# A change to a kernel

A Trainium2 kernel in Tile. Each change is traced through the code before it is run; then its result is given, and at the end why.

## The inputs

The reference program's inputs, by name, type and shape:

~~~text
x: float32 [4, 56, 56, 96]
L0_conv_norm_w: float32 [96]
L0_conv_norm_b: float32 [96]
L0_conv_in_w: float32 [384, 96]
L0_conv_out_w: float32 [96, 192]
L0_conv_ssm_dtw: float32 [4, 192, 12]
L0_conv_ssm_dtb: float32 [4, 192]
L0_conv_ssm_xw: float32 [4, 44, 192]
L0_conv_ssm_Alog: float32 [4, 192, 16]
L0_conv_ssm_D: float32 [4, 192]
L0_conv_dir_w: float32 [4]
L0_conv_norm2_w: float32 [96]
L0_conv_norm2_b: float32 [96]
L0_conv_ffn_w1: float32 [384, 96]
L0_conv_ffn_b1: float32 [384]
L0_conv_ffn_w2: float32 [96, 384]
L0_conv_ffn_b2: float32 [96]
L1_conv_dw_w: float32 [96, 1, 3, 3]
L1_conv_dw_b: float32 [96]
L1_conv_bn1_g: float32 [96]
L1_conv_bn1_b: float32 [96]
L1_conv_bn1_m: float32 [96]
L1_conv_bn1_v: float32 [96]
L1_conv_pw_w: float32 [96, 96]
L1_conv_pw_b: float32 [96]
L1_conv_bn2_g: float32 [96]
L1_conv_bn2_b: float32 [96]
L1_conv_bn2_m: float32 [96]
L1_conv_bn2_v: float32 [96]
L1_conv_ln_g: float32 [96]
L1_conv_ln_b: float32 [96]
L1_conv_in_proj_w: float32 [384, 96]
L1_conv_conv_w: float32 [192, 1, 3, 3]
L1_conv_conv_b: float32 [192]
L1_conv_x_proj_w: float32 [4, 38, 192]
L1_conv_dt_w: float32 [4, 192, 6]
L1_conv_dt_b: float32 [4, 192]
L1_conv_A_logs: float32 [768, 16]
L1_conv_Ds: float32 [768]
L1_conv_out_norm_g: float32 [192]
L1_conv_out_norm_b: float32 [192]
L1_conv_out_proj_w: float32 [96, 192]
L1_conv_fus_w: float32 [96, 192]
L1_conv_fus_b: float32 [96]
L1_conv_fus_ln_g: float32 [96]
L1_conv_fus_ln_b: float32 [96]
L2_attn_Wqkv: float32 [96, 288]
L2_attn_bqkv: float32 [288]
L2_attn_Wff: float32 [96, 96]
L2_attn_bff: float32 [96]
L2_ffn_W1: float32 [384, 96]
L2_ffn_b1: float32 [384]
L2_ffn_W2: float32 [96, 384]
L2_ffn_b2: float32 [96]
L3_attn_Wqkv: float32 [96, 288]
L3_attn_bqkv: float32 [288]
L3_attn_Wff: float32 [96, 96]
L3_attn_bff: float32 [96]
L3_ffn_W1: float32 [384, 96]
L3_ffn_b1: float32 [384]
L3_ffn_W2: float32 [96, 384]
L3_ffn_b2: float32 [96]
~~~

## The kernel

This version passes the check below. Parts that the changes do not touch are left out, as marked.

~~~python
from contextlib import ExitStack
from itertools import chain
import numpy as np
import concourse.bass as bass
import concourse.tile as tile
from concourse import mybir
from concourse._compat import with_exitstack
from concourse.masks import make_identity
F32 = mybir.dt.float32
F16 = mybir.dt.float16
BF16 = mybir.dt.bfloat16
F8 = mybir.dt.float8e5
# ... lines 13 to 16 left out
HS = 56
L = HS * HS
C = 96
DI = 192
NS = 16
NE = 2
NG = 3
NQ = 4
NT = 112
CW = 448
CR = CW // HS
NCW = L // CW
# ... lines 29 to 39 stand in the diff
    def __init__(self, rows):
        self.rows, self.parts, self.at, self.n = rows, [], {}, 0
    def add(self, name, a):
        a = np.asarray(a)
        a = a.reshape(a.shape[0], -1)
        if a.shape[0] < self.rows:
            a = np.concatenate([a, np.zeros((self.rows - a.shape[0], a.shape[1]), a.dtype)], 0)
        self.at[name] = (self.n, a.shape[1])
        self.parts.append(a)
        self.n += a.shape[1]
# ... lines 50 to 54 left out
def lay_out(i):
    i = {k: np.asarray(v) for k, v in i.items()}
    c96, c128, w96, w128, q96, q128 = Cols(C), Cols(128), Cols(C), Cols(128), Cols(C), Cols(128)
    p0, p1 = "L0_conv_", "L1_conv_"
    for n in ("norm_w", "norm_b", "norm2_w", "norm2_b", "ffn_b2"):
        c96.add("0" + n, i[p0 + n][:, None])
    for n in (
        "dw_b bn1_g bn1_b bn1_m bn1_v pw_b bn2_g bn2_b bn2_m bn2_v ln_g ln_b fus_b fus_ln_g fus_ln_b"
    ).split():
        c96.add("1" + n, i[p1 + n][:, None])
    c96.add("1dw_w", i[p1 + "dw_w"].reshape(C, 9))
# ... lines 66 to 70 left out
    scan = (
        (i[p0 + "ssm_xw"], i[p0 + "ssm_dtw"], i[p0 + "ssm_dtb"], i[p0 + "ssm_Alog"], i[p0 + "ssm_D"]),
        (
            i[p1 + "x_proj_w"],
            i[p1 + "dt_w"],
            i[p1 + "dt_b"],
# ... lines 77 to 80 left out
    wd = np.zeros((2, 4, 128, WD), np.float32)
    for l, (xw, dw, db, al, dd) in enumerate(scan):
        r = RANK[l]
        for k in range(4):
# ... lines 85 to 89 left out
            wt = np.zeros((128, C), np.float32)
            for e in range(NE):
                wt[64 * e + 32 : 64 * e + 32 + r] = dw[k].T[:, C * e : C * e + C]
            bias = np.zeros((128, NE), np.float32)
# ... lines 94 to 119 left out
    for l in "23":
        w96.add(l + "qkv", i[f"L{l}_attn_Wqkv"])
        w96.add(l + "ff", i[f"L{l}_attn_Wff"])
        q96.add(l + "w1", i[f"L{l}_ffn_W1"].T)
        q128.add(l + "w2", i[f"L{l}_ffn_W2"].T.reshape(3, 128, C).transpose(1, 0, 2))
    bqkv = np.stack([i[f"L{l}_attn_bqkv"] for l in "23"])
    cols = {"c96": c96, "c128": c128, "w96": w96, "w128": w128, "q96": q96, "q128": q128}
    arrays = {"x": np.ascontiguousarray(i["x"]).reshape(NB, L, C), "bqkv": bqkv, "wd": wd}
    arrays.update({k: v.array() for k, v in cols.items()})
    return arrays, {k: v.at for k, v in cols.items()}
class Net:
    def __init__(self, ctx, tc, aps, at, out):
        self.tc, self.nc, self.aps, self.at, self.out = tc, tc.nc, aps, at, out
        pool = lambda name, **kw: ctx.enter_context(tc.tile_pool(name=name, **kw))
        self.const = pool("const", bufs=1)
        self.big = pool("big", bufs=1)
        self.psum = pool("psum", bufs=1, space=bass.MemoryType.PSUM)
        self.dram = pool("dram", bufs=1, space=bass.MemoryType.DRAM)
        self.setup()
        self.dg = None
        self.U = [self.big.tile([C, L], F32, name=f"U{e}") for e in range(NE)]
        self.Y = [self.big.tile([C, L], F32, name=f"Y{e}") for e in range(NE)]
        self.sp = pool("scan", bufs=2)
        self.wp = pool("work", bufs=2)
        d = lambda name, *shape: [self.dram.tile(list(shape), F32, name=f"{name}{i}") for i in range(NB)]
# ... lines 145 to 151 stand in the diff
        a, n = self.at[group][name]
        return self.tiles[group][:, a : a + n]
    def fold(self, name, w, g=None):
        nc = self.nc
        n = w.shape[1]
        o = self.const.tile([C, n], F32, name=name)
        if g is not None:
            nc.vector.tensor_scalar_mul(o, w, g)
            w = o
        ps = self.ps()
        nc.tensor.matmul(ps[:C, :n], self.avg96, w, start=True, stop=True)
        nc.vector.tensor_tensor(o, w, ps[:C, :n], ALU.subtract)
        return o
    def fold_bias(self, name, w, b, extra=None):
        nc = self.nc
        o = self.const.tile([128, 3], F32, name=name)
        ps = self.ps()
        for m in range(3):
            nc.tensor.matmul(ps[:, m : m + 1], w[:, 128 * m : 128 * m + 128], b, start=True, stop=True)
        if extra is None:
# ... lines 172 to 175 left out
    def small(self, name, rows, cols, *terms):
        nc = self.nc
        o = self.const.tile([rows, cols], F32, name=name)
        ps = self.ps()
# ... lines 180 to 183 left out
    def setup(self):
        nc, tc, const = self.nc, self.tc, self.const
        par = self.par
        self.tiles = {}
# ... lines 188 to 194 left out
        self.ident = const.tile([128, 128], F32, name="ident")
# ... lines 196 to 204 left out
        self.avg96 = const.tile([C, C], F32, name="avg96")
        nc.vector.memset(self.avg96, 1.0 / C)
        self.cen96 = const.tile([C, C], F32, name="cen96")
        nc.vector.tensor_tensor(self.cen96, self.ident[:C, :C], self.avg96, ALU.subtract)
        self.avg192 = const.tile([128, 1], F32, name="avg192")
# ... lines 210 to 216 left out
        self.eps = {}
        for e in (1e-5, 1e-6):
            self.eps[e] = const.tile([128, 1], F32, name=f"eps{int(1e6 * e + 0.5)}")
# ... lines 220 to 239 left out
        self.cscale = const.tile([128, 4], F32, name="cscale")
        nc.vector.memset(self.cscale, 1.0)
        nc.vector.tensor_copy(self.cscale[:NS], w[:NS])
        self.skip = []
# ... lines 244 to 256 left out
        for n, bias in (("bn1", "1dw_b"), ("bn2", "1pw_b")):
# ... lines 258 to 261 left out
            nc.vector.tensor_tensor(s, s, par("c96", f"1{n}_g"), ALU.mult)
            nc.vector.tensor_tensor(t, par("c96", bias), par("c96", f"1{n}_m"), ALU.subtract)
            nc.vector.tensor_tensor(t, t, s, ALU.mult)
            nc.vector.tensor_tensor(t, t, par("c96", f"1{n}_b"), ALU.add)
            bn[n] = (s, t)
        self.bn1 = bn["bn1"]
        self.w1q = const.tile([C, 2, 3, 128], F8, name="w1q")
        self.w2q = const.tile([128, 2, 3, C], F8, name="w2q")
        self.b1q = const.tile([128, 2, 3], F32, name="b1q")
        self.b2q = const.tile([C, 2], F32, name="b2q")
        with tc.tile_pool(name="stage", bufs=1) as st:
# ... lines 273 to 280 left out
                nc.vector.tensor_copy(t, par("c128", l + "b1"), saturate=False)
                nc.vector.tensor_copy(self.b1q[:, n, :], t)
                t = st.tile([C, 1], F8, name="b2s")
                nc.vector.tensor_copy(t, par("c96", l + "b2"), saturate=False)
# ... lines 285 to 288 left out
            c96 = lambda n: par("c96", n)
# ... lines 290 to 301 left out
            for n, l in enumerate("23"):
                f = st.tile([C, 3 * C], F32, name="qkvf")
                w = par("w96", l + "qkv")
                ps = self.ps()
                nc.tensor.matmul(ps[:C, : 3 * C], self.avg96, w, start=True, stop=True)
                nc.vector.tensor_tensor(self.qkv[:C, n], w, ps[:C, : 3 * C], ALU.subtract)
                ps = self.ps()
                nc.tensor.transpose(ps[:C, :C], self.qkv[:C, n, :C], self.ident[:C, :C])
                nc.vector.tensor_copy(self.wqt[:, n], ps[:C, :C])
                nc.vector.tensor_copy(self.wff[:, n], par("w96", l + "ff"))
            s2, t2 = bn["bn2"]
            t = st.tile([C, C], F32, name="pws")
            nc.vector.tensor_scalar_mul(t, par("w96", "1pw"), s2)
            self.wc = self.small("wc", C, C, (t, par("w96", "1fa")))
            self.bf = self.small("bf", C, 1, (par("w96", "1fa"), t2))
            nc.vector.tensor_tensor(self.bf, self.bf, c96("1fus_b"), ALU.add)
            out = par("w96", "1out")
            self.wyg, self.wyb = [], []
            for n, s in (("a", slice(0, 128)), ("b", slice(128, DI))):
                rows = s.stop - s.start
                y = self.small("wy" + n, rows, C, (out[:, s], par("w96", "1fb")))
                for l, p in ((self.wyg, "1g"), (self.wyb, "1b")):
                    t = const.tile([rows, C], F32, name="w" + p + n)
                    nc.vector.tensor_scalar_mul(t, y, par("c128", p + n)[:rows])
                    l.append(t)
# ... lines 327 to 406 stand in the diff
        return ps
    def scans(self):
        nc, sp = self.nc, self.sp
        chunks = []
        for l in range(2):
            for i in range(NB):
                for n, (orient, rev) in enumerate(ORDER):
                    for step in range(NCS):
                        ch = Step()
                        ch.l, ch.i, ch.orient, ch.rev, ch.step = l, i, orient, rev, step
                        ch.k = 2 * orient + rev if l == 0 else orient + 2 * rev
                        ch.c = NCS - 1 - step if rev else step
# ... lines 419 to 440 stand in the diff
            b = self.spread_b(ch, q)
            v = sp.tile([128, NG, CS], F32, name="v", bufs=3)
            ahead = NQ * e + q not in OWN
            if ahead:
                nc.gpsimd.tensor_tensor(v[:, 2], ch.du[e][:, 2], ch.cb[q][:, 1], ALU.mult)
            return b, v, ahead
        nxt = begin(0)
        das = [decay(0, g) for g in range(NG)]
# ... lines 449 to 480 stand in the diff
                if g == 2 and ch.step < NCS - 1:
# ... lines 482 to 497 stand in the diff
            self.y = self.psum.tile([128, 512], F32, tag="y", name="y", bufs=1)[:, :CS]
        for n, g in enumerate((0, 1, 2, 2)):
            nc.tensor.matmul(
                self.y[32 * n : 32 * n + 32], self.four, hc[:, g], start=q == 0 or n == 3, stop=n == 3,
# ... lines 502 to 524 stand in the diff
        blocks = [slice(q * NT, (q + 1) * NT) for q in range(4)]
# ... lines 526 to 560 stand in the diff
        return t
    def diagonals(self, *weights):
        t = self.wp.tile([128, 9, 192], F32, name="dg", bufs=1)
        out, n = [], 0
        for w in weights:
            p = w.shape[0]
# ... lines 567 to 572 stand in the diff
    def conv(self, diag, win, lo, *parts):
        taps = [4, 0, 1, 2, 3, 5, 6, 7, 8]
        for n, tap in enumerate(taps):
            dy, dx = tap // 3 - 1, tap % 3 - 1
            x0, x1 = max(0, -dx), min(HS, HS - dx)
            for ps, r0, rows in parts:
                o = ps.rearrange("p (a b) -> p a b", b=HS)
                a, e = max(r0, -dy), min(r0 + rows, HS - dy)
                self.nc.tensor.matmul(
# ... lines 582 to 589 stand in the diff
        self.nc.sync.dma_start(
# ... lines 591 to 617 stand in the diff
        w2 = par("w128", "0w2").rearrange("p (m c) -> p m c", m=3)
        def part(c):
            s = slice(c * CW, (c + 1) * CW)
# ... lines 621 to 774 stand in the diff
                    return
# ... lines 776 to 809 stand in the diff
        else:
            nc.vector.tensor_tensor(self.g, self.g, ps, ALU.add)
    def attention(self, n):
        nc = self.nc
        m = C + 1
        def step(rows, *terms):
            ps = self.ps()[:rows, :C]
            nc.tensor.matmul(ps, *terms, start=True, stop=True)
# ... lines 818 to 872 stand in the diff
    shape, dtype = inputs["x"].shape, inputs["x"].dtype
    data, at = lay_out(inputs)
    nc = _bacc.Bacc("TRN2", target_bir_lowering=False, num_devices=1)
    arrays, aps = {}, {}
    for name, a in data.items():
        arrays[f"in_{name}_dram"] = a
        aps[name] = nc.dram_tensor(
            f"in_{name}_dram", a.shape, mybir.dt.from_np(a.dtype), kind="ExternalInput"
        ).ap()
    out = nc.dram_tensor("out_0_dram", (NB, L, C), mybir.dt.from_np(dtype), kind="ExternalOutput").ap()
    with tile.TileContext(nc) as tc:
        tile_net(tc, aps, at, out)
    r = _run(nc, [arrays], core_ids=[0])
    return r.results[0]["out_0_dram"].reshape(shape)
~~~

## The check

Each version is built for the chip and then run in the instruction-level simulator with its race detector on. The run must end, and the outputs must be finite and agree with the reference within bounds. A version can fail by a data race, a semaphore race, a deadlock, NaN or inf, wrong values, a read of memory that it has not written, or a refusal by the build. The simulator fills memory that was never written with NaN and refuses most reads of bytes that still belong to an earlier tile. Tile gives a tile its slot at its first write; tiles of one tag take their slots in the order in which the code first writes them, while other ready work may be reordered; a deadlock over slots is found when the kernel is built. The race detector takes semaphore waits and drains, with what follows from them, as order. Queue order serves between TensorE's matmuls and transposes, except in the row-tile case below; on another engine it does not order a compute instruction's write after an earlier compute instruction's read, whatever the distance. It also counts as data races, when nothing orders them, two engines on one PSUM bank and 32-partition quadrant, reads included; two matmuls from different row tiles of one tiling mode into one bank and quadrant; and two Pool instructions in which different Q7 cores both read or both write the same 16 partitions, the cores being counted from each operand's start partition. A wait on an engine's compute instruction covers its earlier compute instructions. Most reads of SBUF or PSUM bytes last written under another tensor's name are refused, padding included.

## Change 1, to the kernel above

~~~diff
--- before.py
+++ after.py
@@ -29,11 +29,13 @@
 CS = 448
 NCS = L // CS
 RANK = (12, 6)
-NW = 10
-NWIN = 2
-UNITS = 4 * NCS * NE * NG * NQ
-OWN = (5, 6)
-LAST = NE * NG * NQ
+NW = 14
+NWIN = 3
+OWN = (4, 5)
+FULL = 4 * NCS * NE * NQ - 13
+TURNS = (150, 150, 150, 150, 150, 220, 220, 220)
+BANKS = 2
+DEPTH = 3
 ORDER = ((0, 0), (0, 1), (1, 0), (1, 1))
 WD = NE * 128 + C + NE + NE * NQ * NG
 class Cols:
@@ -145,7 +147,7 @@
         self.xd, self.xrd = d("x", C, L), d("xr", C, L)
         self.ud, self.zd, self.yd, self.md = d("u", DI, L), d("z", DI, L), d("y", DI, L), d("m", DI, L)
     def ps(self):
-        return self.psum.tile([128, 512], F32, tag="ps", name="ps", bufs=3)
+        return self.psum.tile([128, 512], F32, tag="ps", name="ps", bufs=BANKS)
     def w(self, rows=128):
         return self.wp.tile([128, CW], F32, tag="w", name="w", bufs=NW)[:rows]
     def par(self, group, name):
@@ -327,80 +329,118 @@
     def in_order(self, a, orient, lo, n):
         a = a.rearrange("p (h w) -> p w h" if orient else "p (h w) -> p h w", w=HS)
         return a[:, lo // HS : (lo + n) // HS, :]
+    def pp(self):
+        return self.psum.tile([128, 512], F32, tag="pp", name="pp", bufs=1)[:, :CS]
     def project_step(self, ch):
+        ch.ps = self.pp()
+        for e in range(NE):
+            self.nc.tensor.matmul(
+                ch.ps.rearrange("p (a b) -> p a b", b=HS), ch.par.wx[:, e],
+                self.in_order(self.U[e], ch.orient, ch.c * CS, CS), start=e == 0, stop=e == NE - 1,
+            )
+    def parameters(self, ch):
         nc, sp = self.nc, self.sp
-        l, i, k = ch.l, ch.i, ch.k
         if ch.first:
             for n in range(4):
                 a = slice(n * L // 4, (n + 1) * L // 4)
                 for e in range(NE):
-                    nc.sync.dma_start(self.U[e][:, a], self.ud[i][C * e : C * e + C, a])
+                    nc.sync.dma_start(self.U[e][:, a], self.ud[ch.i][C * e : C * e + C, a])
         if ch.step == 0:
+            self.p = p = Step()
             wd = sp.tile([128, WD], F32, name="wd")
-            nc.sync.dma_start(wd, self.aps["wd"][l, k])
+            nc.sync.dma_start(wd, self.aps["wd"][ch.l, ch.k])
             a = NE * 128
-            self.wx = wd[:C, :a].rearrange("p (e m) -> p e m", e=NE)
-            self.wt = wd[:, a : a + C]
+            p.wx = wd[:C, :a].rearrange("p (e m) -> p e m", e=NE)
+            p.wt = wd[:, a : a + C]
             a += C
-            self.dtb = wd[:C, a : a + NE]
-            na = sp.tile([128, NE, NQ, NG], F32, name="na")
-            nc.scalar.activation(na.rearrange("p e q g -> p (e q g)"), wd[:, a + NE :], AF.Exp)
-            nc.gpsimd.tensor_scalar_mul(na, na, -1.0)
-            self.na = na
-            self.carry = sp.tile([128, NE, NQ, NG], F32, name="carry")
-        ch.na, ch.carry, ch.wt, ch.dtb = self.na, self.carry, self.wt, self.dtb
-        ps = self.ps()[:, :CS]
-        for e in range(NE):
-            nc.tensor.matmul(
-                ps.rearrange("p (a b) -> p a b", b=HS), self.wx[:, e],
-                self.in_order(self.U[e], ch.orient, ch.c * CS, CS), start=e == 0, stop=e == NE - 1,
-            )
+            p.dtb = wd[:C, a : a + NE]
+            p.alog = wd[:, a + NE :]
+            p.na = sp.tile([128, NE, NQ, NG], F32, name="na")
+            p.carry = sp.tile([128, NE, NQ, NG], F32, name="carry")
+        ch.par = self.p
+    def rows(self, ch):
+        nc, sp, p = self.nc, self.sp, ch.par
+        if ch.step == 0:
+            na = p.na.rearrange("p e q g -> p (e q g)")
+            nc.scalar.activation(na, p.alog, AF.Exp)
+            nc.vector.tensor_scalar_mul(na, na, -1.0)
         ch.cf = sp.tile([128, CS], F32, name="cf")
-        if l == 0:
-            nc.scalar.activation(ch.cf, ps, AF.Copy, scale=self.cscale[:, k : k + 1])
+        if ch.l == 0:
+            nc.scalar.activation(ch.cf, ch.ps, AF.Copy, scale=self.cscale[:, ch.k : ch.k + 1])
         else:
-            nc.scalar.copy(ch.cf, ps)
+            nc.scalar.copy(ch.cf, ch.ps)
+    def step_sizes(self, ch):
+        nc = self.nc
         ch.cd = self.dram.tile([2 * NS, CS], F32, tag="cd", name="cd", bufs=3)
         nc.sync.dma_start(ch.cd, ch.cf[: 2 * NS])
-    def step_sizes(self, ch):
-        nc, sp = self.nc, self.sp
-        r = RANK[ch.l]
-        ch.dtc, ch.dd = [], []
-        ps = [self.ps()[:C, :CS] for e in range(NE)]
+        self.step_size(ch, 0)
+    def step_size(self, ch, e):
+        rows = slice(64 * e + 32, 64 * e + 32 + RANK[ch.l])
+        ch.ps = self.pp()[:C]
+        self.nc.tensor.matmul(ch.ps, ch.par.wt[rows], ch.cf[rows], start=True, stop=True)
+    def softplus(self, ch):
         for e in range(NE):
-            rows = slice(64 * e + 32, 64 * e + 32 + r)
-            nc.tensor.matmul(ps[e], ch.wt[rows], ch.cf[rows], start=True, stop=True)
-        for e in range(NE):
-            dt = sp.tile([C, CS], F32, name="dtc")
-            nc.scalar.activation(dt, ps[e], AF.Softplus, bias=ch.dtb[:, e : e + 1])
-            d = self.dram.tile([2, C, CS], F32, tag="dd", name="dd", bufs=4)
-            nc.sync.dma_start(d[0], dt)
+            if e:
+                self.step_size(ch, e)
+            dt = self.sp.tile([C, CS], F32, name="dtc")
+            self.nc.scalar.activation(dt, ch.ps, AF.Softplus, bias=ch.par.dtb[:, e : e + 1])
             ch.dtc.append(dt)
-            ch.dd.append(d)
     def times_u(self, ch, e):
-        nc = self.nc
         du = self.sp.tile([C, CS], F32, name="duc")
-        nc.gpsimd.tensor_tensor(
+        self.nc.gpsimd.tensor_tensor(
             du.rearrange("p (a b) -> p a b", b=HS),
             ch.dtc[e].rearrange("p (a b) -> p a b", b=HS),
             self.in_order(self.U[e], ch.orient, ch.c * CS, CS),
             ALU.mult,
         )
-        nc.sync.dma_start(ch.dd[e][1], du)
-    def spread(self, ch, e):
-        for n, l in ((0, ch.dt), (1, ch.du)):
-            t = self.sp.tile([128, NG, CS], F32, name="dt" if n == 0 else "du")
-            for s in range(4):
-                self.nc.sync.dma_start(
-                    t[32 * s : 32 * s + 32], ch.dd[e][n].rearrange("(g d) t -> d g t", d=32)
-                )
-            l.append(t)
+        ch.duc.append(du)
+    def park(self, l, t):
+        d = self.dram.tile([C, CS], F32, tag="dd", name="dd", bufs=8)
+        self.nc.sync.dma_start(d, t)
+        l.append(d)
+    def spread(self, l, d, name):
+        t = self.sp.tile([128, NG, CS], F32, name=name)
+        for s in range(4):
+            self.nc.sync.dma_start(t[32 * s : 32 * s + 32], d.rearrange("(g d) t -> d g t", d=32))
+        l.append(t)
     def fetch(self, ch, q):
         t = self.sp.tile([128, 2, CS], F32, name="cb", bufs=6)
         rows = ch.cd.rearrange("(k n) t -> n k t", k=2)
         for s in range(4):
             self.nc.sync.dma_start(t[32 * s : 32 * s + 32], rows[q + 4 * s].partition_broadcast(32))
         ch.cb.append(t)
+    def prepare(self, ch, follow, r):
+        if r == 0:
+            self.spread(ch.du, ch.dud[1], "du")
+            self.spread(ch.dt, ch.dtd[1], "dt")
+            self.fetch(ch, 3)
+        if follow is None:
+            return
+        if r == 0:
+            self.rows(follow)
+        elif r == 1:
+            self.step_sizes(follow)
+        elif r == 2:
+            self.softplus(follow)
+        elif r == 3:
+            self.times_u(follow, 0)
+            for e in range(NE):
+                self.park(follow.dtd, follow.dtc[e])
+        elif r == 4:
+            self.times_u(follow, 1)
+            self.park(follow.dud, follow.duc[0])
+            self.spread(follow.dt, follow.dtd[0], "dt")
+        elif r == 5:
+            self.park(follow.dud, follow.duc[1])
+            self.spread(follow.du, follow.dud[0], "du")
+        if r > 4:
+            self.fetch(follow, r - 5)
+    def prepare_ahead(self, far, r):
+        if far is not None:
+            if r == 5:
+                self.parameters(far)
+            elif r == 7:
+                self.project_step(far)
     def spread_b(self, ch, q):
         ps = self.psum.tile([128, 512], F32, tag="b", name="b", bufs=1)[:, :CS]
         self.nc.tensor.matmul(ps, self.sel[:, q], ch.cf, start=True, stop=True)
@@ -419,22 +459,23 @@
                         ch.first = n == 0 and step == 0
                         ch.skip = n == 0
                         ch.last = n == 3 and step == NCS - 1
-                        ch.dt, ch.du, ch.cb = [], [], []
+                        for n_ in ("dt", "du", "cb", "dtc", "duc", "dtd", "dud"):
+                            setattr(ch, n_, [])
                         chunks.append(ch)
-        ch = chunks[0]
-        self.project_step(ch)
-        self.step_sizes(ch)
-        self.times_u(ch, 0)
-        self.spread(ch, 0)
-        self.times_u(ch, 1)
-        for q in range(3):
-            self.fetch(ch, q)
+        first, second = chunks[:2]
+        self.parameters(first)
+        self.project_step(first)
+        for r in range(8):
+            self.prepare(Step(), first, r) if r else self.rows(first)
+        self.parameters(second)
+        self.project_step(second)
         rounds = [(ch, e, q) for ch in chunks for e in range(NE) for q in range(NQ)]
         nexts = dict(zip(chunks, chunks[1:]))
+        afters = dict(zip(chunks, chunks[2:]))
         def decay(n, g):
             ch, e, q = rounds[n]
             da = self.psum.tile([128, 512], F32, tag="da", name="da", bufs=3)[:, :CS]
-            nc.scalar.activation(da, ch.dt[e][:, g], AF.Exp, scale=ch.na[:, e, q, g : g + 1])
+            nc.scalar.activation(da, ch.dt[e][:, g], AF.Exp, scale=ch.par.na[:, e, q, g : g + 1])
             return da
         def begin(n):
             ch, e, q = rounds[n]
@@ -449,32 +490,24 @@
         late = None
         for n, (ch, e, q) in enumerate(rounds):
             r = NQ * e + q
-            follow = nexts.get(ch)
-            if r == 0:
-                self.spread(ch, 1)
-                self.fetch(ch, 3)
-            if follow is not None:
-                if r == 3:
-                    self.project_step(follow)
-                elif r == 4:
-                    self.step_sizes(follow)
-                    self.times_u(follow, 0)
-                elif r == 5:
-                    self.spread(follow, 0)
-                    self.times_u(follow, 1)
-                if r > 4:
-                    self.fetch(follow, r - 5)
             way = slice(None, None, -1) if ch.rev else slice(None)
             end = 0 if ch.rev else CS - 1
             b, v, ahead = nxt
-            at = ch.carry[:, e, q]
+            at = ch.par.carry[:, e, q]
             for g in range(2 if ahead else 3):
                 nc.vector.tensor_tensor(v[:, g], ch.du[e][:, g], b, ALU.mult)
             more = n + 1 < len(rounds)
             if more:
                 nxt = begin(n + 1)
+            self.prepare(ch, nexts.get(ch), r)
+            yield "C", n, r
+            self.prepare_ahead(afters.get(ch), r)
+            if late is not None and late[2] == 0 and n > 1:
+                self.keep_sums(*rounds[n - 2])
             for g in range(NG):
                 da, das[g] = das[g], None
+                if g == 2:
+                    yield "F", n, r
                 nc.vector.tensor_tensor_scan(
                     v[:, g, way], da[:, way], v[:, g, way], at[:, g : g + 1] if ch.step else 0.0, ALU.mult, ALU.add
                 )
@@ -482,16 +515,14 @@
                     nc.scalar.copy(at.unsqueeze(2), v[:, :, end : end + 1])
                 if more:
                     das[g] = decay(n + 1, g)
-                if g < 2:
-                    yield ch
             hc = sp.tile([128, NG, CS], F32, name="hc")
             nc.gpsimd.tensor_tensor(hc, v, ch.cb[q][:, 0].unsqueeze(1).to_broadcast([128, NG, CS]), ALU.mult)
             if late is not None:
                 self.add_up(*late)
             late = (ch, e, q, hc)
-            yield ch
         self.add_up(*late)
-        yield None
+        self.keep_sums(ch, e, q)
+        yield "C", len(rounds), 0
     def add_up(self, ch, e, q, hc):
         nc = self.nc
         if q == 0:
@@ -502,23 +533,22 @@
             )
         if q < NQ - 1:
             return
+        o = self.y[:C].rearrange("p (a b) -> p a b", b=HS)
+        a, w = (self.U[e], self.skip[ch.l][:, e]) if ch.skip else (self.Y[e], self.ident[:C, :C])
+        nc.tensor.matmul(o, w, self.in_order(a, ch.orient, ch.c * CS, CS), start=False, stop=True)
+    def keep_sums(self, ch, e, q):
         y = self.in_order(self.Y[e], ch.orient, ch.c * CS, CS)
-        o = self.y[:C].rearrange("p (a b) -> p a b", b=HS)
-        if ch.skip:
-            u = self.in_order(self.U[e], ch.orient, ch.c * CS, CS)
-            nc.tensor.matmul(o, self.skip[ch.l][:, e], u, start=False, stop=True)
-        else:
-            nc.tensor.matmul(o, self.ident[:C, :C], y, start=False, stop=True)
-        nc.scalar.copy(y, o)
+        self.nc.scalar.copy(y, self.y[:C].rearrange("p (a b) -> p a b", b=HS))
         if ch.last:
-            nc.sync.dma_start(self.yd[ch.i][C * e : C * e + C], self.Y[e])
+            self.nc.sync.dma_start(self.yd[ch.i][C * e : C * e + C], self.Y[e])
     def factor(self, x):
-        nc = self.nc
-        xc = self.ps()
-        nc.tensor.matmul(xc[:C, :CW], self.cen96, x, start=True, stop=True)
-        sq = self.w(C)
-        nc.scalar.activation(sq, xc[:C, :CW], AF.Square)
-        return sq, xc[:C, :CW]
+        xc = self.ps()[:C, :CW]
+        self.nc.tensor.matmul(xc, self.cen96, x, start=True, stop=True)
+        return xc
+    def squares(self, xc):
+        sq = self.w(xc.shape[0])
+        self.nc.scalar.activation(sq, xc, AF.Square)
+        return sq
     def spread_factor(self, eps, *terms):
         nc = self.nc
         ps = self.ps()
@@ -526,35 +556,51 @@
         for q, b in enumerate(blocks):
             for n, (sq, avg) in enumerate(terms):
                 nc.tensor.matmul(ps[:NT, q : q + 1], sq[:, b], avg, start=n == 0, stop=n == len(terms) - 1)
-        rs = self.wp.tile([NT, 4], F32, name="rs", bufs=2)
+        yield "F0"
+        rs = self.wp.tile([NT, 4], F32, name="rs", bufs=6)
         nc.scalar.activation(rs, ps[:NT, :4], AF.Identity, bias=self.eps[eps][:NT])
         nc.gpsimd.tensor_tensor(rs, rs, self.power[:NT], ALU.pow)
+        yield "C1"
         ps = self.ps()[:C, :CW]
         for q, b in enumerate(blocks):
             nc.tensor.matmul(
                 ps[:, b], rs[:, q : q + 1].to_broadcast([NT, C]), self.ident[:NT, :NT], start=True, stop=True
             )
         return ps
+    def normed(self, eps, x, held, out=None):
+        xc = self.factor(x)
+        yield "F0"
+        sq = self.squares(xc)
+        yield "C1"
+        f = yield from self.spread_factor(eps, (sq, self.avg96[:, :1]))
+        yield f"C{held}"
+        out = self.w(C) if out is None else out
+        self.nc.vector.tensor_tensor(out, x, f, ALU.mult)
+        return out
     def project(self, l, i, xr, s):
         nc = self.nc
         b = self.in_b[l]
         d = (self.ud, self.md)[l][i]
-        tiles = []
-        for m in range(3):
-            ps = self.ps()[:, :CW]
-            nc.tensor.matmul(ps, self.in_w[l][:, 128 * m : 128 * m + 128], xr, start=True, stop=True)
-            t = self.w()
-            if m == 0:
-                nc.scalar.activation(t, ps, AF.Identity, bias=b[:, 0:1])
-                nc.sync.dma_start(d[:128, s], t)
-            elif m == 1:
-                nc.scalar.activation(t, ps, AF.Silu, bias=b[:, 1:2])
-                nc.sync.dma_start(self.zd[i][:128, s], t)
-            else:
-                nc.scalar.activation(t[64:], ps[64:], AF.Silu, bias=b[64:, 2:3])
-                nc.sync.dma_start(self.zd[i][128:, s], t[64:])
-                nc.scalar.activation(t[:64], ps[:64], AF.Identity, bias=b[:64, 2:3])
-                nc.sync.dma_start(d[128:, s], t[:64])
+        yield "C2"
+        ps = []
+        for m in (1, 2):
+            ps.append(self.ps()[:, :CW])
+            nc.tensor.matmul(ps[-1], self.in_w[l][:, 128 * m : 128 * m + 128], xr, start=True, stop=True)
+        yield "C1"
+        t = [self.w(), self.w()]
+        nc.scalar.activation(t[0], ps[0], AF.Silu, bias=b[:, 1:2])
+        nc.scalar.activation(t[1][64:], ps[1][64:], AF.Silu, bias=b[64:, 2:3])
+        nc.scalar.activation(t[1][:64], ps[1][:64], AF.Identity, bias=b[:64, 2:3])
+        p = self.ps()[:, :CW]
+        nc.tensor.matmul(p, self.in_w[l][:, :128], xr, start=True, stop=True)
+        yield "F0"
+        nc.sync.dma_start(self.zd[i][:128, s], t[0])
+        nc.sync.dma_start(self.zd[i][128:, s], t[1][64:])
+        nc.sync.dma_start(d[128:, s], t[1][:64])
+        t = self.w()
+        nc.scalar.activation(t, p, AF.Identity, bias=b[:, 0:1])
+        yield "C0"
+        nc.sync.dma_start(d[:128, s], t)
     def get(self, d, rows, s):
         t = self.w(rows)
         self.nc.sync.dma_start(t, d[:, s])
@@ -567,6 +613,7 @@
             d = t[:p, :, n : n + p]
             for tap in range(9):
                 self.nc.gpsimd.tensor_scalar_mul(d[:, tap], self.ident[:p, :p], w[:, tap : tap + 1])
+                yield "F0"
             out.append(d)
             n += p
         return out
@@ -582,8 +629,8 @@
                     o[:, a - r0 : e - r0, x0:x1], diag[:, tap], win[:, a + dy - lo : e + dy - lo, x0 + dx : x1 + dx],
                     start=n == 0, stop=n == 8,
                 )
-            if n % 3 == 2:
-                yield
+            if n % 2 and n < 8:
+                yield "C1"
     def window(self, d, rows, c):
         lo, hi = max(0, CR * c - 1), min(HS, CR * c + CR + 1)
         t = self.wp.tile([128, CR + 2, HS], F32, name="win", bufs=NWIN)[:rows]
@@ -591,27 +638,38 @@
             t[:, : hi - lo].rearrange("p a b -> p (a b)"), d[:, lo * HS : hi * HS]
         )
         return t, lo
+    def overlap(self, part, n, depth):
+        live, c = [], 0
+        while live or c < n:
+            if self.slot == "C" and c < n and len(live) < depth:
+                live.append([part(c), "C0", 0])
+                c += 1
+            for g in list(live):
+                new = int(g[1][1:])
+                if g[1][0] == self.slot and sum(h[2] for h in live) - g[2] + new <= BANKS:
+                    g[1], g[2] = next(g[0], None), new
+                    if g[1] is None:
+                        live.remove(g)
+            yield
     def load(self, i):
         nc = self.nc
         def part(c):
             s = slice(c * CW, (c + 1) * CW)
             t = self.w(NT)[:, : 4 * C].rearrange("q (t c) -> q t c", t=4)
             nc.sync.dma_start(t, self.aps["x"][i, s].rearrange("(t q) c -> q t c", q=NT))
+            yield "C0"
+            yield "C1"
             ps = self.ps()[:C, :CW]
             for q in range(4):
                 nc.tensor.transpose(ps[:, q * NT : (q + 1) * NT], t[:, q, :], self.ident[:NT, :NT])
+            yield "F0"
             x = self.w(C)
             nc.scalar.copy(x, ps)
+            yield "C1"
             nc.sync.dma_start(self.xd[i][:, s], x)
-            yield
-            sq, _ = self.factor(x)
-            yield
-            f = self.spread_factor(1e-6, (sq, self.avg96[:, :1]))
-            xr = self.w(C)
-            nc.vector.tensor_tensor(xr, x, f, ALU.mult)
-            yield
-            self.project(0, i, xr, s)
-        yield from overlap(part, NCW)
+            xr = yield from self.normed(1e-6, x, 0)
+            yield from self.project(0, i, xr, s)
+        yield from self.overlap(part, NCW, DEPTH)
     def middle(self, i):
         nc = self.nc
         par = self.par
@@ -621,154 +679,191 @@
             d, z = self.yd[i], self.zd[i]
             ya, yb, za, zb = self.get(d[:128], 128, s), self.get(d[128:], 64, s), self.get(z[:128], 128, s), self.get(z[128:], 64, s)
             x = self.get(self.xd[i], C, s)
+            yield "C0"
+            yield "C1"
             nc.vector.tensor_tensor(ya, ya, za, ALU.mult)
             nc.vector.tensor_tensor(yb, yb, zb, ALU.mult)
-            yield
             ps = self.ps()[:C, :CW]
             nc.tensor.matmul(ps, par("w128", "0outa"), ya, start=True, stop=False)
             nc.tensor.matmul(ps, par("w128", "0outb")[:64], yb, start=False, stop=True)
+            yield "C1"
             nc.vector.tensor_tensor(x, x, ps, ALU.add)
-            yield
-            sq, _ = self.factor(x)
-            yield
-            f = self.spread_factor(1e-6, (sq, self.avg96[:, :1]))
-            xr = self.w(C)
-            nc.vector.tensor_tensor(xr, x, f, ALU.mult)
-            yield
-            g = []
-            for m in range(3):
-                ps = self.ps()[:, :CW]
-                nc.tensor.matmul(ps, self.w1[:, m * 128 : (m + 1) * 128], xr, start=True, stop=True)
+            xr = yield from self.normed(1e-6, x, 1)
+            g, ps = [], [self.ps()[:, :CW]]
+            nc.tensor.matmul(ps[0], self.w1[:, :128], xr, start=True, stop=True)
+            yield "C0"
+            g.append(self.w())
+            nc.scalar.activation(g[0], ps[0], AF.Gelu, bias=self.b1[:, :1])
+            yield "C2"
+            for m in (1, 2):
+                ps.append(self.ps()[:, :CW])
+                nc.tensor.matmul(ps[m], self.w1[:, m * 128 : (m + 1) * 128], xr, start=True, stop=True)
+            yield "C0"
+            for m in (1, 2):
                 g.append(self.w())
-                nc.scalar.activation(g[m], ps, AF.Gelu, bias=self.b1[:, m : m + 1])
-            yield
+                nc.scalar.activation(g[m], ps[m], AF.Gelu, bias=self.b1[:, m : m + 1])
+            yield "C1"
             ps = self.ps()[:C, :CW]
             for m in range(3):
                 nc.tensor.matmul(ps, w2[:, m, :], g[m], start=m == 0, stop=m == 2)
+            yield "C1"
             nc.vector.scalar_tensor_tensor(x, ps, par("c96", "0ffn_b2"), x, ALU.add, ALU.add)
             nc.sync.dma_start(self.xd[i][:, s], x)
-            yield
-            sq, _ = self.factor(x)
-            yield
-            f = self.spread_factor(1e-5, (sq, self.avg96[:, :1]))
-            xr = self.w(C)
-            nc.vector.tensor_tensor(xr, x, f, ALU.mult)
-            yield
-            self.project(1, i, xr, s)
-        yield from overlap(part, NCW)
+            xr = yield from self.normed(1e-5, x, 0)
+            yield from self.project(1, i, xr, s)
+        yield from self.overlap(part, NCW, DEPTH)
         if self.dg is None:
-            self.dg = self.diagonals(par("c128", "1conv_wa"), par("c128", "1conv_wb")[:64])
+            yield from self.run(self.diagonals(par("c128", "1conv_wa"), par("c128", "1conv_wb")[:64]))
+            self.dg = self.got
         dga, dgb = self.dg
         def convolve(c):
             s = slice(c * CW, (c + 1) * CW)
             wa, lo = self.window(self.md[i][:128], 128, c)
             wb, _ = self.window(self.md[i][128:], 64, c)
+            yield "C0"
+            yield "C1"
             ps = self.ps()[:, :CW]
             yield from self.conv(dga, wa, lo, (ps, c * CR, CR))
+            yield "C1"
             t = self.w()
             nc.scalar.activation(t, ps, AF.Silu, bias=par("c128", "1conv_ba"))
-            nc.sync.dma_start(self.ud[i][:128, s], t)
             ps = self.ps()
-            t = self.w(64)
             o = [ps[64 * h : 64 * h + 64, : CW // 2] for h in range(2)]
             yield from self.conv(dgb, wb, lo, *[(o[h], c * CR + h * CR // 2, CR // 2) for h in range(2)])
+            nc.sync.dma_start(self.ud[i][:128, s], t)
+            yield "C0"
+            t = self.w(64)
             for h in range(2):
                 nc.scalar.activation(
                     t[:, h * CW // 2 : (h + 1) * CW // 2], o[h], AF.Silu, bias=par("c128", "1conv_bb")[:64]
                 )
+            yield "C0"
             nc.sync.dma_start(self.ud[i][128:, s], t)
-        yield from overlap(convolve, NCW, 1)
+        yield from self.overlap(convolve, NCW, 2)
+    def run(self, part):
+        def whole(_):
+            yield "C1"
+            self.got = yield from part
+        yield from self.overlap(whole, 1, 1)
     def tail(self, i):
         nc = self.nc
         par = self.par
         if len(self.dg) > 1:
-            self.dg = self.diagonals(par("c96", "1dw_w"))
+            yield from self.run(self.diagonals(par("c96", "1dw_w")))
+            self.dg = self.got
         (dgx,) = self.dg
         def part(c):
             s = slice(c * CW, (c + 1) * CW)
             d, z = self.yd[i], self.zd[i]
-            ya, yb, za, zb = self.get(d[:128], 128, s), self.get(d[128:], 64, s), self.get(z[:128], 128, s), self.get(z[128:], 64, s)
-            pa, pb = self.ps()[:, :CW], self.ps()[:64, :CW]
+            za, zb = self.get(z[:128], 128, s), self.get(z[128:], 64, s)
+            win, lo = self.window(self.xd[i], C, c)
+            yield "C0"
+            yield "C1"
+            ps = self.ps()[:C, :CW]
+            yield from self.conv(dgx, win, lo, (ps, c * CR, CR))
+            ya, yb = self.get(d[:128], 128, s), self.get(d[128:], 64, s)
+            yield "F0"
+            fo = self.w(C)
+            nc.scalar.activation(fo, ps, AF.Relu, bias=self.bn1[1], scale=self.bn1[0])
+            yield "C1"
+            ps = self.ps()[:C, :CW]
+            nc.tensor.matmul(ps, self.wc, fo, start=True, stop=False)
+            nc.tensor.matmul(ps, self.wyb[0], za, start=False, stop=False)
+            nc.tensor.matmul(ps, self.wyb[1], zb, start=False, stop=True)
+            yield "F0"
+            nc.scalar.activation(fo, ps, AF.Identity, bias=self.bf)
+            yield "C1"
+            pa = self.ps()[:, :CW]
             nc.tensor.matmul(pa, self.cen192, ya, start=True, stop=False)
             nc.tensor.matmul(pa, self.neg192[:64], yb, start=False, stop=True)
+            yield "F1"
+            sa = self.squares(pa)
+            yield "C1"
+            nc.vector.tensor_tensor(za, za, pa, ALU.mult)
+            pb = self.ps()[:64, :CW]
             nc.tensor.matmul(pb, self.neg192[:, :64], ya, start=True, stop=False)
             nc.tensor.matmul(pb, self.cen192[:64, :64], yb, start=False, stop=True)
-            nc.scalar.activation(ya, pa, AF.Square)
+            yield "F1"
             nc.scalar.activation(yb, pb, AF.Square)
-            aa, ab = self.w(), self.w(64)
-            nc.vector.tensor_tensor(aa, za, pa, ALU.mult)
-            nc.vector.tensor_tensor(ab, zb, pb, ALU.mult)
-            yield
-            f = self.spread_factor(1e-5, (ya, self.avg192), (yb, self.avg192[:64]))
+            yield "C1"
+            nc.vector.tensor_tensor(zb, zb, pb, ALU.mult)
+            f = yield from self.spread_factor(1e-5, (sa, self.avg192), (yb, self.avg192[:64]))
+            yield "F0"
             rs = self.w(C)
             nc.scalar.copy(rs, f)
+            yield "C1"
             ps = self.ps()[:C, :CW]
-            nc.tensor.matmul(ps, self.wyg[0], aa, start=True, stop=False)
-            nc.tensor.matmul(ps, self.wyg[1], ab, start=False, stop=True)
-            fo = self.w(C)
-            nc.vector.tensor_tensor(fo, rs, ps, ALU.mult)
-            yield
-            win, lo = self.window(self.xd[i], C, c)
-            ps = self.ps()[:C, :CW]
-            yield from self.conv(dgx, win, lo, (ps, c * CR, CR))
-            co = self.w(C)
-            nc.scalar.activation(co, ps, AF.Relu, bias=self.bn1[1], scale=self.bn1[0])
-            ps = self.ps()[:C, :CW]
-            nc.tensor.matmul(ps, self.wc, co, start=True, stop=False)
-            nc.tensor.matmul(ps, self.wyb[0], za, start=False, stop=False)
-            nc.tensor.matmul(ps, self.wyb[1], zb, start=False, stop=True)
-            nc.vector.scalar_tensor_tensor(fo, ps, self.bf, fo, ALU.add, ALU.add)
-            yield
-            sq, xc = self.factor(fo)
+            nc.tensor.matmul(ps, self.wyg[0], za, start=True, stop=False)
+            nc.tensor.matmul(ps, self.wyg[1], zb, start=False, stop=True)
+            yield "C1"
+            nc.vector.tensor_tensor(rs, rs, ps, ALU.mult)
+            nc.vector.tensor_tensor(fo, fo, rs, ALU.add)
+            xc = self.factor(fo)
+            yield "F0"
+            sq = self.squares(xc)
             nc.scalar.activation(fo, xc, AF.Copy, scale=par("c96", "1fus_ln_g"))
-            yield
-            f = self.spread_factor(1e-5, (sq, self.avg96[:, :1]))
+            yield "C1"
+            f = yield from self.spread_factor(1e-5, (sq, self.avg96[:, :1]))
+            yield "C1"
             nc.vector.tensor_tensor(fo, fo, f, ALU.mult)
             x = self.w(C)
             r = c * CR - lo
             nc.vector.scalar_tensor_tensor(
                 x, fo, par("c96", "1fus_ln_b"), win[:, r : r + CR].rearrange("p a b -> p (a b)"), ALU.add, ALU.add
             )
-            yield
             nc.sync.dma_start(self.md[i][:C, s], x)
             yield from self.gram(0, i, c, x, s)
-        yield from overlap(part, NCW)
+        yield from self.overlap(part, NCW, DEPTH)
         for n in range(2):
-            wq, bq = self.attention(n)
-            yield
+            yield from self.run(self.attention(n))
+            wq, bq = self.got
             def ffn(c):
                 s = slice(c * CW, (c + 1) * CW)
                 d = self.md[i][:C]
                 x, xr = self.get(d, C, s), self.get(self.xrd[i], C, s)
+                yield "C0"
+                yield "C1"
                 ps = self.ps()[:C, :CW]
                 nc.tensor.matmul(ps, wq, xr, start=True, stop=True)
+                yield "C1"
                 nc.vector.scalar_tensor_tensor(x, ps, bq, x, ALU.add, ALU.add)
-                yield
-                sq, xc = self.factor(x)
+                xc = self.factor(x)
+                yield "F0"
+                sq = self.squares(xc)
                 xs = self.w(C)
                 nc.scalar.copy(xs, xc)
-                yield
-                f = self.spread_factor(1e-5, (sq, self.avg96[:, :1]))
-                xq = self.wp.tile([C, CW], F8, name="xq", bufs=1)
+                yield "C1"
+                f = yield from self.spread_factor(1e-5, (sq, self.avg96[:, :1]))
+                yield "C1"
+                xq = self.wp.tile([C, CW], F8, name="xq", bufs=DEPTH)
                 nc.vector.tensor_tensor(xq, xs, f, ALU.mult, saturate=False)
-                yield
-                hq = self.wp.tile([128, 3, CW], F8, name="hq", bufs=1)
+                h = self.wp.tile([128, 3, CW], F16, name="h", bufs=1)
+                ps = self.ps()[:, :CW]
+                nc.tensor.matmul(ps, self.w1q[:, n, 0, :], xq, start=True, stop=True)
+                yield "F0"
+                nc.scalar.copy(h[:, 0], ps)
+                yield "C2"
+                ps = []
+                for m in (1, 2):
+                    ps.append(self.ps()[:, :CW])
+                    nc.tensor.matmul(ps[-1], self.w1q[:, n, m, :], xq, start=True, stop=True)
+                yield "F0"
+                for m in (1, 2):
+                    nc.scalar.copy(h[:, m], ps[m - 1])
+                yield "C1"
+                hq = self.wp.tile([128, 3, CW], F8, name="hq", bufs=2)
                 for m in range(3):
-                    ps = self.ps()[:, :CW]
-                    nc.tensor.matmul(ps, self.w1q[:, n, m, :], xq, start=True, stop=True)
-                    h = self.wp.tile([128, CW], F16, name="h", bufs=1)
-                    nc.scalar.copy(h, ps)
-                    nc.vector.tensor_scalar(h, h, self.b1q[:, n, m : m + 1], 0.0, ALU.add, ALU.max)
-                    nc.vector.tensor_copy(hq[:, m], h, saturate=False)
-                yield
+                    nc.vector.tensor_scalar(h[:, m], h[:, m], self.b1q[:, n, m : m + 1], 0.0, ALU.add, ALU.max)
+                nc.vector.tensor_copy(hq, h, saturate=False)
                 ps = self.ps()[:C, :CW]
                 for m in range(3):
                     nc.tensor.matmul(ps, self.w2q[:, n, m, :], hq[:, m], start=m == 0, stop=m == 2)
-                y = self.wp.tile([128, CW], F16, name="h", bufs=1)[:C]
+                yield "F0"
+                y = self.wp.tile([C, CW], F16, name="yq", bufs=DEPTH)
                 nc.scalar.copy(y, ps)
+                yield "C1"
                 nc.vector.tensor_scalar(y, y, self.b2q[:, n : n + 1], None, ALU.add)
                 nc.vector.tensor_tensor(x, x, y, ALU.add)
-                yield
                 if n == 0:
                     nc.sync.dma_start(d[:, s], x)
                     yield from self.gram(1, i, c, x, s)
@@ -776,34 +871,34 @@
                 ps = self.ps()
                 for q in range(4):
                     nc.tensor.transpose(ps[:NT, q * C : (q + 1) * C], x[:, q * NT : (q + 1) * NT], self.ident[:C, :C])
+                yield "F0"
                 o = self.w()
                 nc.scalar.copy(o[:NT, : 4 * C], ps[:NT, : 4 * C])
+                yield "C0"
                 nc.sync.dma_start(
                     self.out[i, s].rearrange("(t q) c -> q t c", q=NT),
                     o[:NT, : 4 * C].rearrange("q (t c) -> q t c", t=4),
                 )
-            yield from overlap(ffn, NCW)
+            yield from self.overlap(ffn, NCW, DEPTH)
     def gram(self, n, i, c, x, s):
         nc = self.nc
-        sq, _ = self.factor(x)
-        yield
-        f = self.spread_factor(1e-5, (sq, self.avg96[:, :1]))
-        xr = self.wp.tile([C + 1, CW], F32, name="xra", bufs=1)
-        nc.gpsimd.memset(xr[C : C + 1], 1.0)
-        nc.vector.tensor_tensor(xr[:C], x, f, ALU.mult)
+        xr = self.wp.tile([C + 1, CW], F32, name="xra", bufs=DEPTH)
+        nc.vector.memset(xr[C : C + 1], 1.0)
+        yield from self.normed(1e-5, x, 1, xr[:C])
         nc.sync.dma_start(self.xrd[i][:, s], xr[:C])
-        yield
         m = C + 1
         ps = self.ps()
         for q in range(4):
             nc.tensor.transpose(ps[:NT, q * m : (q + 1) * m], xr[:, q * NT : (q + 1) * NT], self.ident[:m, :m])
+        yield "F0"
         t = self.w()
         nc.scalar.copy(t[:NT, : 4 * m], ps[:NT, : 4 * m])
-        yield
+        yield "C1"
         ps = self.ps()[:m, :m]
         for q in range(4):
             a = t[:NT, q * m : (q + 1) * m]
             nc.tensor.matmul(ps, a, a, start=q == 0, stop=q == 3)
+        yield "C0"
         if c == 0:
             self.g = self.wp.tile([m, m], F32, name="gram", bufs=2)
             nc.vector.tensor_copy(self.g, ps)
@@ -818,55 +913,64 @@
             o = self.wp.tile([m, C], F32, tag="at", name="at", bufs=2)[:rows]
             return ps, o
         ps, gv = step(m, self.g, self.qkv[:, n, 2 * C :])
+        yield "C1"
         nc.vector.tensor_copy(gv, ps)
         ps, kv = step(C, gv, self.qkv[:, n, C : 2 * C])
+        yield "C1"
         nc.vector.tensor_tensor(kv, ps, self.mask.rearrange("p a b -> p (a b)"), ALU.mult)
         ps, p = step(C, kv, self.wff[:, n])
+        yield "C1"
         nc.vector.tensor_copy(p, ps)
         l = "23"[n]
         ps = self.ps()[:C, :1]
         nc.tensor.matmul(ps, p, self.par("c96", l + "bq"), start=True, stop=True)
+        yield "C1"
         bq = self.wp.tile([C, 1], F32, name="bq", bufs=2)
         nc.vector.tensor_tensor(bq, ps, self.par("c96", l + "bff"), ALU.add)
         ps, _ = step(C, self.wqt[:, n], p)
+        yield "C0"
         wq = self.wp.tile([C, C], F32, name="wq", bufs=2)
         nc.vector.tensor_copy(wq, ps)
         return wq, bq
 class Step:
     pass
-def overlap(part, n, depth=2):
-    live, done, c = [], object(), 0
-    while live or c < n:
-        if c < n and len(live) < depth:
-            live.append(part(c))
-            c += 1
-        for g in list(live):
-            if next(g, done) is done:
-                live.remove(g)
-            yield
 @with_exitstack
 def tile_net(ctx: ExitStack, tc: tile.TileContext, aps, at, out):
     net = Net(ctx, tc, aps, at, out)
-    for _ in net.load(0):
-        pass
+    def alone(stage):
+        net.slot = "C"
+        for _ in stage:
+            net.slot = "CF"[net.slot == "C"]
+    alone(net.load(0))
     beside = [
         [net.load(1), net.load(2), net.load(3)], [net.middle(0)], [net.middle(1)], [net.middle(2)], [net.middle(3)],
         [net.tail(0)], [net.tail(1)], [net.tail(2)],
     ]
-    lengths = [120] + 4 * [125] + 3 * [275]
-    rest = iter(())
-    for n, ch in enumerate(net.scans()):
-        p, u = divmod(n, UNITS)
-        if u == 1 and p < len(beside):
-            rest, taken = chain(*beside[p]), 0
-        if u >= 1:
-            due = lengths[min(p, 7)] * u // (UNITS - LAST)
-            if u >= UNITS - LAST:
-                due = 10**6
-            while taken < due and next(rest, rest) is not rest:
+    rounds = 4 * NCS * NE * NQ
+    E = mybir.EngineType
+    with tc.manual_schedule(engines={E.PE, E.Activation, E.DVE, E.Pool}):
+        rest = iter(())
+        for slot, n, r in net.scans():
+            p, u = divmod(n, rounds)
+            net.slot = slot
+            if slot == "C" and u == 1 and p < 8:
+                rest, taken = chain(*beside[p]), 0
+            if u < 1 or p == 8:
+                continue
+            if slot == "F":
+                next(rest, None)
+            elif (r != 2 or p > 4) and taken * FULL <= TURNS[p] * u:
                 taken += 1
-    for _ in net.tail(3):
-        pass
+                next(rest, None)
+            if u == FULL and slot == "F":
+                left = 0
+                while True:
+                    net.slot = "CF"[net.slot == "C"]
+                    if next(rest, rest) is rest:
+                        break
+                    left += 1
+                print("phase", p, "turns", taken, "left", left)
+    alone(net.tail(3))
 def kernel(**inputs):
     import concourse.bacc as _bacc
     from concourse.bass_utils import run_bass_kernel_spmd as _run
~~~

### Trace

1. The hunks, in order.
 - Constants: `NW` 10 to 14, `NWIN` 2 to 3, `OWN` (4, 5), and new `FULL`, `TURNS`, `BANKS`, `DEPTH`.
 - `ps()`: bufs 3 to 2.
 - Chunk preparation: split into `parameters`, `project_step`, `rows`, `step_sizes`, `softplus`, `times_u`, `park`, `spread`, `prepare` and `prepare_ahead`. There is a new PSUM tag `pp` (1), and DRAM tag `dd` now has bufs 8.
 - `scans`: yields ("C"/"F", n, r). The copy of `y` moves from `add_up` to `keep_sums`, called in a later round.
 - Side stages: `normed`, `project`, `conv`, `load`, `middle`, `tail`, `gram` and `attention` yield a slot letter and a bank count. `overlap` becomes a method with a bank budget.
 - Side buffers: `xra`, `xq`, `h`, `hq`, `yq` and `rs` change bufs or shape.
 - `tile_net`: `manual_schedule` on four engines and a new pacing loop.

2. PSUM banks: `ps` 2, `pp` 1, `b` 1, `da` 3, `y` 1 make 8. The chip has 8, so they fit.

3. `FULL` = 4·7·2·4 − 13 = 211 rounds, with `L` = 3136 and `NCS` = 7, so a phase has 224 rounds. `U` is reloaded by `parameters(far)` for a chunk with `ch.first`, at r = 5 of chunk 26, which is u = 213. The flush at `u == FULL and slot == "F"` comes at 211, so `ud` of the next image is traced as written first. Readers of the old `U`: `project_step(far)` runs at r = 7, `times_u(follow, ...)` is issued at r = 3 and 4, and the skip matmul reads `U` only when `ch.skip` holds. The reload therefore follows the old readers in the code.

4. Is `pp`, with one slot, ever wanted twice? `project_step` runs at r = 7. `rows` reads it at the next r = 0, and `step_size(ch, 0)` takes it at r = 1. `softplus` reads it at r = 2, then takes and reads it for e = 1. Every taker follows the previous reader, so no cycle forms on PE or Activation.

5. Does every round find its tiles? At r = 4, the multiplies use `ch.du[1]`, spread at r = 0. At r = 7 `begin(n+1)` uses `follow.du[0]` and `follow.cb[0]`, both made at r = 5, and the decay uses `follow.dt[0]` from r = 4. `cb` with bufs 6: the seventh tile (follow's third, r = 7) needs the slot of `ch.cb[0]`, last read at r = 4. All lists are filled in time.

6. Tag `y`, bufs 1. `keep_sums(*rounds[n - 2])` runs in round n when `late[2] == 0`. The next `y` tile is first written by `add_up(*late)` at the end of that same round. The reader comes first, so the slot frees.

7. Tag `w` in `tail` at depth 3. A part peaks at six tiles: `za, zb, ya, yb, fo, sa`. With `BANKS = 2` the two older parts always take their bank before the third, which waits before its convolution with `za, zb`. A first-trip walk: at slot F8 part 0 holds 6, part 1 holds 5 and part 2 holds 2, giving 13. At F9, after `ya` of part 0 is spent, the count is 5 + 6 + 2 = 13. This stays under 14.

8. Tag `win` in `convolve`: two parts want four windows of three slots. The fourth, `wb` of part 1, is a DMA on the sync queue, which is outside the manual engines. It waits for `wa` of part 0, whose convolution is earlier in PE's order. No cycle forms there. In `tail` there is one window per part, three in all.

9. Does the delayed `keep_sums` still precede the reader of `yd`? `keep_sums` is what runs `dma_start(self.yd[ch.i][C * e : C * e + C], self.Y[e])` for `ch.last`. For image 0 the last rounds are 219 (e = 0, q = 3) and 223 (e = 1, q = 3). Round 219 is kept at n = 221. For round 223 the condition needs `late` to be round 224 (q = 0), so it is kept at n = 225.

10. Within round 225 the order is `self.prepare(...)`, `yield "C", n, r`, `self.prepare_ahead(...)`, then `self.keep_sums(*rounds[n - 2])`. The yield comes before the copy and its DMA.

11. The consumer at that yield: divmod(225, 224) = (1, 1), so p = 1, u = 1 and r = 1. `slot == "C" and u == 1` sets `rest = chain(*beside[1])`, which is `net.middle(0)`, and `taken` to 0. `u < 1` is false. The pacing test `taken * FULL <= TURNS[p] * u` is 0 <= 150, so `next(rest, None)` runs at once. No skip applies, since r is 1.

12. What does that first turn issue? `overlap` sees `self.slot == "C"`, appends `[part(0), "C0", 0]`, and in the same call resumes it, since 0 + 0 <= 2. The part then runs `self.get(d[:128], 128, s)` and `self.get(d[128:], 64, s)` with `d = self.yd[0]`, before its first `yield "C0"`.

13. Rows 96 to 191 of `yd[0]` are written by the e = 1 DMA alone, in step 9. At this point only rows 0 to 95 (n = 221) have a traced write. `ya` takes rows 96 to 127 and `yb` takes rows 128 to 191, columns 0 to 447. Could Tile still put the write first? Its dependencies follow the traced order, so the later write becomes a write after this read and waits for it. `yd` is a separate DRAM tile per image, and phase 0 wrote those rows nowhere else. The bytes have never been written.

14. Did the older code guard this? It needed `taken < due` with due = 125·u // 648, first true at u = 6, after `add_up` in the first round of the phase. The new pacing starts at u = 1, and the write has moved one round later. The same happens at p = 2, 3 and 4 with `middle(1..3)`. `tail` reads `yd` only after its convolution, so it escapes.

15. SBUF growth is roughly 20 KiB per partition, in `w`, `win`, `xra`, `yq` and others. The `const` tiles are mostly left out, so the total cannot be formed. What `manual_schedule` does beyond fixing order is not visible either.

16. Weighing. The early read of `yd[0]` is fixed by code order and met on every schedule, shortly after phase 1 begins. It is ordered against the later write, so a race is not the expected report. The rows hold the simulator's NaN fill, so NaN is the neighbouring way to report the same fault. A build deadlock over slots or lack of space is possible but was not found. The forecast is a failure by reading memory never written.

Verdict before the run: it reads memory that it has not written, or goes out of bounds (chance of passing: 6 in 100).

### Result

The version deadlocked.

~~~text
DeadlockException: Deadlock detected!
Tile h_44336 (needed by I-44347, InstTensorCopy from kernel.py::844) is waiting for a slot of tag 'h' (without tag= or offset=, a tile's tag is its name) of pool 'work' (bufs=1); all of that tag's slots are held by h_44281.
Tile y_44387 (needed by I-44388, InstMatmult from kernel.py::531) is waiting for a slot of tag 'y' (without tag= or offset=, a tile's tag is its name) of pool 'psum' (bufs=1); all of that tag's slots are held by y_44223.
Tile wd_48695 (needed by I-48696, InstDMACopy from kernel.py::351) is waiting for a slot of tag 'wd' (without tag= or offset=, a tile's tag is its name) of pool 'scan' (bufs=2); all of that tag's slots are held by wd_44199, wd_46512.
Tile cb_44602 (needed by I-44603, InstDMACopy from kernel.py::410) is waiting for a slot of tag 'cb' (without tag= or offset=, a tile's tag is its name) of pool 'scan' (bufs=6); all of that tag's slots are held by cb_44186, cb_44234, cb_44274, cb_44325, cb_44529, cb_44571.
Tile win_49999 (needed by I-50000, InstDMACopy from kernel.py::637) is waiting for a slot of tag 'win' (without tag= or offset=, a tile's tag is its name) of pool 'work' (bufs=3); all of that tag's slots are held by win_49072, win_49109, win_49145.
If the tiles on a line above must be live at the same time, raise bufs= for their tag or give some of them another tag.
  line 987, in kernel: with tile.TileContext(nc) as tc:
~~~

## Trying a fix

Activation is in the manual order, and tag `h` has `bufs=1`. In `ffn` one part copies `h[:, 0]` at "F0", holding no bank, and then waits for "C2". With the three parts of `DEPTH`, another part holding a bank can meanwhile reach its own `h[:, 0]` copy. That copy needs h_44336 while h_44281 still lacks its `h[:, m]` copies, which stand later on Activation: a cycle. The y, wd, cb and win lines likely queue behind it. The change's split at "C2", with Activation in the manual order, set this off. A repair must keep one `h` open at a time; holding a bank from its first copy to its last read does so without more SBUF. Steps 9 to 14 also hold: `middle` reads `yd` at u = 1, before `keep_sums`, so side stages must start at u = 2.

~~~diff
--- before.py
+++ after.py
@@ -835,20 +835,20 @@
                 yield "C1"
                 f = yield from self.spread_factor(1e-5, (sq, self.avg96[:, :1]))
-                yield "C1"
+                yield "C0"
                 xq = self.wp.tile([C, CW], F8, name="xq", bufs=DEPTH)
                 nc.vector.tensor_tensor(xq, xs, f, ALU.mult, saturate=False)
+                yield "C2"
                 h = self.wp.tile([128, 3, CW], F16, name="h", bufs=1)
+                ps = []
+                for m in range(2):
+                    ps.append(self.ps()[:, :CW])
+                    nc.tensor.matmul(ps[m], self.w1q[:, n, m, :], xq, start=True, stop=True)
+                yield "F1"
+                for m in range(2):
+                    nc.scalar.copy(h[:, m], ps[m])
                 ps = self.ps()[:, :CW]
-                nc.tensor.matmul(ps, self.w1q[:, n, 0, :], xq, start=True, stop=True)
-                yield "F0"
-                nc.scalar.copy(h[:, 0], ps)
-                yield "C2"
-                ps = []
-                for m in (1, 2):
-                    ps.append(self.ps()[:, :CW])
-                    nc.tensor.matmul(ps[-1], self.w1q[:, n, m, :], xq, start=True, stop=True)
-                yield "F0"
-                for m in (1, 2):
-                    nc.scalar.copy(h[:, m], ps[m - 1])
+                nc.tensor.matmul(ps, self.w1q[:, n, 2, :], xq, start=True, stop=True)
+                yield "F1"
+                nc.scalar.copy(h[:, 2], ps)
                 yield "C1"
                 hq = self.wp.tile([128, 3, CW], F8, name="hq", bufs=2)
@@ -954,7 +954,7 @@
             p, u = divmod(n, rounds)
             net.slot = slot
-            if slot == "C" and u == 1 and p < 8:
+            if slot == "C" and u == 2 and p < 8:
                 rest, taken = chain(*beside[p]), 0
-            if u < 1 or p == 8:
+            if u < 2 or p == 8:
                 continue
             if slot == "F":
~~~

"C2" is granted only when the other parts hold nothing, and the part then counts 2, 1, 1, 1 banks until `hq` is written, so no second `h` can open. A part asks for two only from zero, so `overlap` cannot stall on that request. Part 0 still reaches `gram` first. Starting at u = 2 puts the last `keep_sums` before `middle`. No buffer grows. The remaining risk is what the stopped build hid: later slots, or races in the scan. Chance of passing: 77 in 100.

The patched version passed the check.

The run confirms that both hunks together build and pass; neither was tested alone, and the patched version was not run on a chip. It cures the fault. It lets only one `ffn` part at a time be between its "C2" and the writing of `hq`: the others get no bank while that part counts two, and share the one that is left while it counts one. It sets `rest` a round later; where `p` is at most 4, `r != 2 or p > 4` also skips that round's C turn, so the side stage issues its first work two rounds later than in change 1. "A repair must keep one `h` open" is false: `bufs=DEPTH` for `h`, SBUF permitting, would give every live part its own slot. "Must start at u = 2" also: an earlier `keep_sums` would do.

## Why change 1 failed

`manual_schedule` keeps Activation in code order, so a tile's first write there may not wait for a slot whose release needs a later Activation instruction. The rule comes from the code and the message. Before the change no `yield` stood between the first write of an `h` tile and its last read, so parts could not interleave there.

The second fault's rule: a read traced before the only write of its bytes stays before it.

On a chip. The build stops while the instructions are being ordered, so no program exists and nothing reaches a chip.

The trace in hindsight. No step visited `name="h", bufs=1`; step 1 merely listed `h`. Steps 4 to 8 tested other tags for cycles. Step 7's "the two older parts always take their bank before the third" was argued for `tail` and fails in `ffn`: in C7, counting from part 0's start in C slot 0, part 0 is refused its `C2`, while part 2 may take a bank beside part 1's. Walking `sum(h[2] for h in live) - g[2] + new <= BANKS` through the first eight C slots and the F slots between and after them would have shown two `h` tiles wanted at once.

Step 16's "deadlock over slots … is possible but was not found" placed the build fault second, although the build precedes any simulated read. Step 6's order for `y` holds; its line in the message is likely downstream.

The second fault, `yd[0]` read in round 225 before `keep_sums`, follows from the code, but no run showed it. The patched version does not have it: `if slot == "C" and u == 2 and p < 8:` sets `rest` in round 226, after that copy and its DMA; the test `r != 2 or p > 4` skips that round's C turn, so the first reads come in round 227.

To carry over. When generators share a bank budget and fixed engine order, walk the turns for each tile that stays in use across a `yield` and whose tag has fewer slots than the live parts together can want tiles of it: an older part can be refused its banks, most easily when it asks for more than one, while a younger one reaches the same tag.
